# A change to a kernel

A Trainium2 kernel in raw Bass. Each change is traced through the code before it is run; then its result is given, and at the end why.

## The inputs

From the reference program:

~~~python
kernel_name = 'mk_recurrent_d1_jaxref_r2_12dc44'
~~~

The reference program's inputs, by name, type and shape:

~~~text
L0_attn_x: float32 [4, 1024, 1024]
L0_attn_qkv_w: float32 [3072, 1024]
L0_attn_qkv_norm_w: float32 [1024]
L0_attn_proj_w: float32 [1024, 1024]
L0_attn_proj_norm_w: float32 [1024]
L0_attn_norm_w: float32 [1024]
L0_attn_s: float32 [16]
L0_ffn_weight: float32 [1024, 1024]
L0_ffn_bias: float32 [1024]
~~~

## The kernel

This version passes the check below. Parts that the changes do not touch are left out, as marked.

~~~python
from contextlib import ExitStack
import concourse.bass as bass
from concourse import mybir
ALU = mybir.AluOpType
ACT = mybir.ActivationFunctionType
AX_X = mybir.AxisListType.X
F32 = mybir.dt.float32
F32R = mybir.dt.float32r
F16 = mybir.dt.float16
F8 = mybir.dt.float8e4
P = 128
BANK = 512
T = 128
CHUNKS = 2
BT = CHUNKS * T
# ... lines 16 to 23 left out
FFN, QKV, PROJ = 0, 1, 2
DMA = 16
def numbered(events):
    return {event: n + 1 for n, event in enumerate(events)}
def program(nc, x, qkv_w, proj_w, decay, ffn_w, ffn_b, norm_cols, out):
    batch, seq, C = x.shape
    H = decay.shape[0]
    D = C // H
    NCB = C // P
    HALF = C // BANK
    CPH = NCB // HALF
    NB = batch * seq // BT
    NCHUNK = seq // T
    assert 2 * D == P and T == P and C == HALF * BANK and seq % BT == 0 and HALF == CHUNKS == 2
    PR = NCB
    x_rows = x.rearrange("b n c -> (b n) c")
    out_rows = out.rearrange("b n c -> (b n) c")
    with ExitStack() as ctx:
# ... lines 42 to 45 left out
        def sem(name):
            return ctx.enter_context(nc.semaphore(name))
# ... lines 48 to 51 left out
        proj_q = sb("proj_q", [P, NCB, C], F8)
        xt = sb("xt", [P, 2, CHUNKS, C])
# ... lines 54 to 72 left out
        o_hi = sb("o_hi", [P, CHUNKS, PR, T], F16)
        o_lo = sb("o_lo", [P, CHUNKS, PR, T], F16)
        sb("raw_alone", [P, RAW * C - ARENA - C - CHUNKS * C - CHUNKS * C])
        gate_odd = sb("gate_odd", [P, CHUNKS, C])
        gates = (gate_even, gate_odd)
# ... lines 78 to 103 left out
        wscale = sb("wscale", [P, 12])
# ... lines 105 to 115 left out
        NG = 4
        ring = ps("ring", [P, NG, BANK])
# ... lines 118 to 122 left out
        s_cols = sem("cols_loaded")
        s_bias, s_stok = sem("bias_loaded"), sem("s_tok_loaded")
        s_bias_ps, s_bias_made, s_peak_ps = sem("bias_spread_ps"), sem("bias_made"), sem("peak_ps")
        s_ident, s_iota, s_cut = sem("ident_made"), sem("iotas_made"), sem("mask_cut")
        s_state0 = sem("state_zeroed")
        s_ones, s_peak = sem("constants_set"), sem("peak_taken")
        s_cols_made, s_neg, s_tables = sem("cols_made"), sem("decay_negated"), sem("tables_made")
        s_exps = sem("exponents_made")
        s_w = [sem(f"w_loaded{i}") for i in range(RAW + 2)]
        s_abs_dve, s_abs_act = sem("w_abs_dve"), sem("w_abs_act")
        s_round, s_wout = sem("w_rounded"), sem("w_out")
        s_tot, s_tot_ps, s_scale = sem("w_total"), sem("w_total_ps"), sem("w_scale")
        s_x = [[sem(f"x_loaded{k}{c}") for c in range(CHUNKS)] for k in range(2)]
        s_out = [[sem(f"out_stored{k}{c}") for c in range(CHUNKS)] for k in range(2)]
        s_stats, s_lnvar, s_rms, s_rho, s_amp, s_beta = (
            sem(n) for n in ("ln_stats", "ln_var", "ln_pow", "ln_rho", "ln_amp", "ln_beta"))
        s_y, s_yt, s_ahi, s_alo, s_bf, s_bhi, s_blo = (
            sem(n) for n in ("y_made", "y_turned", "a_hi_made", "a_lo_made", "b_full_made", "b_hi_made", "b_lo_made"))
        s_ffn, s_z, s_gate = sem("ffn_ps"), sem("z_made"), sem("gate_made")
        s_qk, s_q, s_k, s_vps, s_v = sem("qk_ps"), sem("q_made"), sem("k_made"), sem("v_ps"), sem("v_made")
        s_ql, s_kt, s_kl, s_kv = sem("q_decayed"), sem("k_turned"), sem("k_decayed"), sem("kv_ps_made")
        s_sd, s_st = sem("state_decayed"), sem("state_made")
        s_sc, s_scm, s_o = sem("scores_ps"), sem("scores_masked"), sem("o_ps_made")
        s_sq, s_ohi, s_olo, s_sqw, s_red = (
            sem(n) for n in ("sq_made", "o_hi_made", "o_lo_made", "sq_weighted", "sq_summed"))
        s_sqt, s_gvar, s_gpow, s_gamma = sem("sq_total_ps"), sem("gamma_var"), sem("gamma_pow"), sem("gamma_diag")
        s_sum_cols = sem("sum_cols_made")
        s_ow, s_spread, s_os = sem("o_weighted"), sem("gamma_spread_ps"), sem("o_scaled")
        s_pr, s_m, s_add = sem("proj_ps"), sem("gated"), sem("out_added")
        def chunk(i, c):
            return i * CHUNKS + c
        def is_first(g):
            return g % NCHUNK == 0
        def is_last(g):
            return g % NCHUNK == NCHUNK - 1
        def passes_on(g):
            return g - g // NCHUNK
        def takes_over(g):
            return g - (g + NCHUNK - 1) // NCHUNK
        def of_half(i, c, h):
            return chunk(i, c) * HALF + h + 1
        def of_ffn(i, c, h):
            return h * CHUNKS + c + 1 if i == 0 else of_half(i, c, h)
        def turns(i, c, again=False):
            return chunk(i, c) + (CHUNKS if again or i > 1 else 0)
        QKV_TILES = 3 * NCB
# ... lines 169 to 173 left out
        ffn_loads = [("ffn", t) for t in range(NCB)]
        qkv_loads = [("qkv", t) for t in (*range(NCB, QKV_TILES), *range(NCB))]
        proj_loads = [("proj", t) for t in (NCB - 2, NCB - 1, *range(2, NCB - 2), 0, 1)]
        loads = ffn_loads + qkv_loads + proj_loads
        in_slot = {s: [key for key in loads if slot_of[key] == s] for s in range(RAW + 2)}
        loaded_at = {key: DMA * (n + 1) for s in range(RAW + 2) for n, key in enumerate(in_slot[s])}
        last_in_slot = {key: in_slot[s][n - 1] if n else None for s in range(RAW + 2) for n, key in enumerate(in_slot[s])}
        qkv_order = [0, 1]
        for j in range(PR):
            qkv_order += [t for t in (2 * j + 2, 2 * j + 3) if t < 2 * NCB]
            if j >= 2:
                qkv_order.append(2 * NCB + j - 2)
        qkv_order += [QKV_TILES - 2, QKV_TILES - 1]
# ... lines 187 to 196 stand in the diff
        sum_col = {key: n for n, key in enumerate(ffn_loads + proj_loads + pairs)}
        N_SUMS = (NCB, len(pairs), NCB)
        N_MEAN = (NCB, QKV_TILES, NCB)
        FIRST = (0, 2 * NCB, NCB)
        CLIP = (0.0, QKV_CLIP, QKV_CLIP)
        means = [FFN, QKV, PROJ]
        tot_at = {which: n + 1 for n, which in enumerate(means)}
        SCALE_AT = {FFN: 0, QKV: 4, PROJ: 9}
        INV_FFN, FFN_SCALED, INV_QKV, ALPHA, INV_PROJ, OUT_SCALED = 3, 4, 7, 9, 12, 14
        ring_uses = [("y", 0, c, h) for c in range(CHUNKS) for h in range(HALF)]
# ... lines 207 to 210 left out
        for i in range(NB):
# ... lines 212 to 221 left out
            for c in range(CHUNKS):
                turned = "b" if i == 0 else "y"
                if i < 2:
                    ring_uses.append(("v", i, 1, c))
                else:
                    ring_uses.append(("ffn", i, c, 0))
                if c == 1:
                    ring_uses.append(("total", i, 0))
                if not is_last(chunk(i, c)):
# ... lines 231 to 238 stand in the diff
                    for h in range(HALF):
                        ring_uses += [(turned, i + 1, 0, h)] * (i + 1 < NB) + [("v", i, 1, h)] * (i > 1)
                else:
                    for h in range(HALF):
                        ring_uses += [(turned, i + 1, 1, h)] * (i + 1 < NB)
                        if i < 2 and h == 0:
                            ring_uses.append(("spread", i, 0))
                    for h in range(HALF):
# ... lines 247 to 253 stand in the diff
        def emptied(use):
            kind = use[0]
            if kind == "mean":
                return s_scale, SCALE_AT[use[1]] + 1
            if kind == "y":
                return s_alo, of_half(*use[1:])
            if kind == "b":
                return s_bf, of_half(*use[1:])
            if kind == "ffn":
# ... lines 263 to 271 left out
            if kind == "spread":
                return s_os, chunk(use[1], use[2]) + 1
            return s_m, of_half(*use[1:])
        def emptied_before(*use):
# ... lines 276 to 282 stand in the diff
            return sum(not summed_at_once(k) for k in range(g + 1))
        def b_of(i, c, half):
            if (i, c) == (0, 1):
                return mask[:, 1, half * CPH:(half + 1) * CPH, :]
            return b_full[:, half, :, :]
        def o_parts(i, c):
# ... lines 289 to 294 stand in the diff
            def free_bank(*use):
                if (by := emptied_before(*use)) is not None:
                    pe.wait_ge(*by)
                return bank_of(*use)
            def mean(which):
                if which == FFN:
                    pe.wait_ge(s_ones, 6)
                    to = ffn_total
                else:
                    to = ring[:, free_bank("mean", which), 0:1]
                pe.wait_ge(s_tot, tot_at[which])
# ... lines 306 to 311 stand in the diff
                              start=True, stop=True).then_inc(s_bias_ps, 1)
            def turn_peaks():
                pe.wait_ge(s_ident, 2)
                pe.wait_ge(s_peak, 1)
# ... lines 316 to 320 left out
            def turn_y(i, c, half, again=False):
                pe.wait_ge(s_y, turns(i, c, again) + 1)
                b = free_bank("b" if again else "y", i, c, half)
                for j in range(CPH):
                    cb = half * CPH + j
                    ins = pe.transpose(ring[:, b, j * P:(j + 1) * P], y[:, cb * P:(cb + 1) * P], ident[:, :])
                ins.then_inc(s_yt, 1)
            def ffn(i, c, half):
                ts = slice(c * T, (c + 1) * T)
                cs = slice(half * BANK, (half + 1) * BANK)
                if i == 0:
                    pe.wait_ge(s_wout, w_n["ffn", (half + 1) * CPH - 1])
                pe.wait_ge(s_alo, of_half(i, c, 1))
# ... lines 334 to 339 stand in the diff
                for cb in range(NCB):
                    for part in (a_hi, a_lo):
                        ins = pe.matmul(to, part[:, cb, ts], ffn_q[:, cb, cs],
# ... lines 343 to 355 stand in the diff
                                            start=(cb == 0 and part is b_hi), stop=(cb == NCB - 1 and part is b_lo))
                ins.then_inc(s_qk, 1)
            def project_v(i, c, half):
                ts = slice(c * T, (c + 1) * T)
                cs = slice(half * BANK, (half + 1) * BANK)
                if i == 0 and c == 0:
                    pe.wait_ge(s_wout, w_n["qkv", 2 * NCB + (half + 1) * CPH - 1])
                b = free_bank("v", i, c, half)
                for cb in range(NCB):
                    for part in (b_hi, b_lo):
                        ins = pe.matmul(ring[:, b, :], part[:, cb, ts],
                                        qkv_q[:, cb, 2 * C + half * BANK:2 * C + (half + 1) * BANK],
                                        start=(cb == 0 and part is b_hi), stop=(cb == NCB - 1 and part is b_lo))
                ins.then_inc(s_vps, 1)
            def scores(i, c):
                g = chunk(i, c)
                ts = slice(c * T, (c + 1) * T)
# ... lines 373 to 379 stand in the diff
                for half in range(HALF):
                    for j in range(CPH):
                        r = half * CPH + j
                        for e in range(2):
                            rows = slice(e * D, (e + 1) * D)
                            ins = pe.matmul(att_ps[:, 2 * half + e, j, :], k_t[rows, r, ts], q_t[rows, r, ts],
                                            start=True, stop=True)
                    ins.then_inc(s_sc, 1)
            def turn_k(i, c):
                for half in range(HALF):
                    b = free_bank("k", i, c, half)
                    for j in range(CPH):
                        ins = pe.transpose(ring[:, b, j * P:(j + 1) * P], k_t[:, half * CPH + j, c * T:(c + 1) * T],
                                           ident[:, :])
                    ins.then_inc(s_kt, 1)
            def update_state(i, c):
# ... lines 396 to 398 left out
                pe.wait_ge(s_v, of_half(i, c, 1))
                if n > 0:
                    pe.wait_ge(s_st, 2 * n)
                for r in range(PR):
                    for e in range(2):
                        hs = slice(r * P + e * D, r * P + (e + 1) * D)
                        ins = pe.matmul(kv_ps[e * D:(e + 1) * D, r, :], k_decay[:, hs], v_tok[:, c, hs],
                                        start=True, stop=True)
                ins.then_inc(s_kv, 1)
            def outputs(i, c, half):
# ... lines 409 to 414 left out
                if half == 0:
                    pe.wait_ge(s_v, of_half(i, c, 1))
                pe.wait_ge(s_scm, 2 * (n + 1))
                for j in range(CPH):
# ... lines 419 to 424 left out
                    for e in range(2):
                        ins = pe.matmul(att_ps[e * D:(e + 1) * D, half, j, :],
# ... lines 427 to 429 left out
                ins.then_inc(s_o, 1)
            def output_scale(i, c):
                b = free_bank("total", i, c)
                if summed_at_once(chunk(i, c)):
                    pe.wait_ge(s_sq, HALF * (chunk(i, c) + 1))
                    pe.wait_ge(s_sum_cols, 2)
                    for r in range(PR):
                        ins = pe.matmul(ring[:, b, 0:2], sq[:, 0, r, :], sum_cols[:, r, :],
                                        start=r == 0, stop=r == PR - 1)
                    ins.then_inc(s_sqt, 1)
                    return
                pe.wait_ge(s_red, sums(chunk(i, c)))
                for kind in range(2):
                    ins = pe.matmul(ring[:, b, kind:kind + 1], sq_sum[:, c, kind, :], mean_w[:, :],
                                    start=True, stop=True)
                ins.then_inc(s_sqt, 1)
            def spread_gamma(i, c):
                pe.wait_ge(s_gamma, chunk(i, c) + 1)
                b = free_bank("spread", i, c)
                pe.matmul(ring[:, b, 0:T], mean_sq[:, :], diag[:, c, :], start=True, stop=True).then_inc(s_spread, 1)
            def project_out(i, c, half):
# ... lines 451 to 466 stand in the diff
                if i < 2:
                    project_v(i, 1, c)
                else:
                    ffn(i, c, 0)
                if c == 1:
                    output_scale(i, 0)
                if not is_last(g):
# ... lines 474 to 481 stand in the diff
                        spread_gamma(i, 0)
                    if more:
                        turn_y(i + 1, 1, 0, again=i == 0)
                    if i < 2:
                        spread_gamma(i, 0)
                    if more:
                        turn_y(i + 1, 1, 1, again=i == 0)
# ... lines 489 to 492 left out
                if c == 0:
                    for half in range(HALF):
                        if more:
                            turn_y(i + 1, 0, half, again=i == 0)
                        if i > 1:
                            project_v(i, 1, half)
                else:
                    project_out(i, 0, 0)
# ... lines 501 to 508 stand in the diff
            turn_y(0, 1, 0)
            turn_y(0, 1, 1)
            spread_peaks()
            mean(FFN)
            spread_bias()
            ffn(0, 0, 0)
            ffn(0, 1, 0)
            ffn(0, 0, 1)
            turn_y(1, 0, 0)
            turn_y(1, 0, 1)
            ffn(0, 1, 1)
            turn_y(1, 1, 0)
# ... lines 521 to 528 stand in the diff
            mean(PROJ)
            project_v(0, 0, 1)
            for i in range(NB):
                if i > 0:
                    for j in range(PR):
# ... lines 534 to 536 left out
                        if j == 2:
                            spread_gamma(i - 1, 1)
                        if j in (4, 6):
                            project_out(i - 1, 1, j // 2 - 2)
                    project_v(i, 0, 0)
# ... lines 542 to 549 stand in the diff
                for tile in tiles:
                    dve.wait_ge(s_w[slot_of[tile]], loaded_at[tile])
                slot = slot_of[tiles[0]]
                of = raw_tile(slot) if len(tiles) == 1 else raw[:, slot:slot + 2, :].rearrange("p s n -> p (s n)")
                dve.tensor_reduce(wsum[:, col:col + 1], of, AX_X, ALU.add,
                                  apply_absolute_value=True).then_inc(s_abs_dve, 1)
            def mean(which):
                first, n, at = FIRST[which], N_MEAN[which], SCALE_AT[which]
                dve.wait_ge(s_abs_dve, sum_dve[{FFN: ffn_loads[-2], QKV: pairs_dve[-1], PROJ: proj_loads[-1]}[which]])
                if which != PROJ:
                    dve.wait_ge(s_abs_act, sum_act[{FFN: ffn_loads[-1], QKV: pairs_act[-1]}[which]])
                dve.tensor_reduce(wtot[:, which:which + 1], wsum[:, first:first + N_SUMS[which]], AX_X,
                                  ALU.add).then_inc(s_tot, 1)
# ... lines 563 to 565 left out
                dve.tensor_scalar(scale, total, 1.0 / (n * P), CLIP[which],
                                  ALU.mult, ALU.max).then_inc(s_scale, 1)
                dve.wait_ge(s_scale, at + 1)
                dve.tensor_scalar(inv, scale, FFN_EPS if which == FFN else 0.0, None, ALU.add).then_inc(s_scale, 1)
                dve.wait_ge(s_scale, at + 2)
                dve.reciprocal(inv, inv).then_inc(s_scale, 1)
            def round_weights(key):
                which = {"ffn": FFN, "qkv": QKV, "proj": PROJ}[key[0]]
                slot = slot_of[key]
                if key in (ffn_loads[0], ("qkv", qkv_order[0]), proj_loads[0]):
                    dve.wait_ge(s_scale, {FFN: INV_FFN, QKV: INV_QKV, PROJ: INV_PROJ}[which])
                dve.wait_ge(s_w[slot], loaded_at[key])
                dve.tensor_scalar(raw_tile(slot), raw_tile(slot), wscale[:, 2 * which + 1:2 * which + 2], MAGIC,
                                  ALU.mult, ALU.add).then_inc(s_round, 1)
            def take_peaks():
                dve.wait_ge(s_cols, DMA)
                dve.tensor_reduce(peak[:, 0:2], cols[:, 0:3:2, :], AX_X, ALU.max,
                                  apply_absolute_value=True).then_inc(s_peak, 1)
            def join_peaks():
# ... lines 585 to 590 left out
                dve.tensor_scalar(peak[0:2, 8:10], ident[0:2, 0:2], peak[0:2, 7:8], float(C),
                                  ALU.mult, ALU.mult).then_inc(s_peak, 1)
            def channel_weights():
# ... lines 594 to 598 left out
                dve.tensor_scalar(cols[:, 0, :], cols[:, 0, :], peak[:, 4:5], None, ALU.mult).then_inc(s_cols_made, 1)
            def output_weights():
                dve.tensor_scalar(cols[:, 2, :], cols[:, 2, :], peak[:, 5:6], float(D) ** -0.5,
                                  ALU.mult, ALU.mult).then_inc(s_cols_made, 1)
                dve.wait_ge(s_cols_made, 2)
                dve.tensor_tensor(cols[:, 2, :], cols[:, 2, :], cols[:, 1, :], ALU.mult).then_inc(s_cols_made, 1)
                dve.wait_ge(s_cols_made, 3)
                dve.tensor_tensor(cols[:, 1, :], cols[:, 1, :], cols[:, 1, :], ALU.mult).then_inc(s_cols_made, 1)
                dve.memset(sum_cols[:, :, 0:1], 1.0 / C).then_inc(s_sum_cols, 1)
                dve.wait_ge(s_cols_made, 4)
                dve.tensor_scalar(sum_cols[:, :, 1:2], cols[:, 1, :].unsqueeze(2), 1.0 / C, None,
                                  ALU.mult).then_inc(s_sum_cols, 1)
            def negate_decay():
                dve.wait_ge(s_iota, 3)
                dve.tensor_scalar(diff, diff, 0.0, None, ALU.max).then_inc(s_neg, 1)
                dve.wait_ge(s_stok, DMA)
                by_side = s_tok[:, :].rearrange("p (r e) -> p e r", e=2)
                for e in range(2):
                    rows = slice(e * D, (e + 1) * D)
                    dve.tensor_scalar(s_pair[rows, :], by_side[rows, e, :], -1.0, None, ALU.mult).then_inc(s_neg, 1)
                dve.wait_ge(s_neg, 3)
                dve.tensor_scalar(s_tok[:, :], s_tok[:, :], -1.0, None, ALU.mult).then_inc(s_neg, 1)
            def norm_stats(i, c):
# ... lines 622 to 625 left out
                for half in range(HALF):
                    ins = dve.bn_stats(k[:, 6 * half:6 * half + 6], src[:, half * BANK:(half + 1) * BANK])
# ... lines 628 to 636 left out
            def normalise(i, c, again=False):
                g = chunk(i, c)
                n = turns(i, c, again)
                k = ln[:, (i % 2) * CHUNKS + c, :]
                dve.wait_ge(s_rho, g + 1)
                if n > 0:
                    dve.wait_ge(s_yt, HALF * n)
                if again and c == 0:
                    dve.wait_ge(s_wout, w_n[proj_loads[0]])
                dve.tensor_scalar(y[:, :], xt[:, i % 2, c, :], k[:, 12:13], k[:, 20:21],
                                  ALU.subtract, ALU.mult).then_inc(s_y, 1)
# ... lines 648 to 675 left out
            def ffn_bias(i, c, half):
                cs = slice(half * BANK, (half + 1) * BANK)
                dve.wait_ge(s_ffn, of_ffn(i, c, half))
                if half == 0:
                    dve.wait_ge(s_beta, chunk(i, c) + 1)
                    if i > 1:
                        dve.wait_ge(s_add, of_half(i - 2, c, 1))
                if (i, c, half) == (0, 0, 0):
                    dve.wait_ge(s_bias_made, HALF)
                if (i, c, half) == (1, 0, 0):
                    dve.wait_ge(s_wout, w_n["qkv", NCB + 1])
                bank = att_bank(HALF * c + half) if early_bank(i, c, half) else ring[:, bank_of("ffn", i, c, half), :]
                dve.scalar_tensor_tensor(
                    out=gates[i % 2][:, c, cs], in0=bank,
                    scalar=ln[:, (i % 2) * CHUNKS + c, 22:23], in1=bias[:, cs],
                    op0=ALU.mult, op1=ALU.add).then_inc(s_z, 1)
            def mask_scores(i, c):
# ... lines 693 to 696 left out
                for half in range(HALF):
# ... lines 698 to 700 left out
                    for e in range(2):
                        dve.tensor_tensor(scores_m[:, half, e, :, :], att_ps[:, 2 * half + e, :, :],
                                          mask[:, e, half * CPH:(half + 1) * CPH, :], ALU.mult).then_inc(s_scm, 1)
            def decay_k(i, c):
                n = passes_on(chunk(i, c))
                heads = 2 * CPH
                for half in range(HALF):
# ... lines 708 to 712 left out
                    dve.tensor_tensor(
# ... lines 714 to 716 left out
                        ALU.mult).then_inc(s_kl, 1)
            def add_state(i, c):
# ... lines 719 to 728 left out
                for e in range(2):
                    rows, cs = slice(e * D, (e + 1) * D), slice(e * D, (e + 1) * D)
# ... lines 731 to 733 left out
                    else:
                        dve.tensor_tensor(to, to, kv_ps[rows, :, :], ALU.add).then_inc(s_st, 1)
            def weight_o(i, c, half):
# ... lines 737 to 742 left out
                else:
                    dve.wait_ge(s_olo, g)
                dve.tensor_tensor(ow[:, hs, :], att_ps[:, half, :, :], over_tokens(cols[:, 2, hs], T),
                                  ALU.mult).then_inc(s_ow, 1)
            def scale_o(i, c):
# ... lines 748 to 751 left out
                for rs in o_parts(i, c):
                    dve.tensor_tensor(ow[:, rs, :], ow[:, rs, :], spread.to_broadcast([P, rs.stop - rs.start, T]),
                                      ALU.mult).then_inc(s_os, 1)
            def split_o(i, c):
                for n, rs in enumerate(o_parts(i, c)):
                    dve.wait_ge(s_ohi, chunk(i, c) + n + 1)
                    dve.tensor_tensor(o_lo[:, c, rs, :], ow[:, rs, :], o_hi[:, c, rs, :], ALU.subtract).then_inc(s_olo, 1)
            def output_scale(i, c):
# ... lines 760 to 763 left out
                dve.tensor_scalar(k[:, 0:1], bank[:, 0:1], NORM_EPS, None, ALU.add).then_inc(s_gvar, 1)
                dve.wait_ge(s_gvar, 2 * g + 1)
                dve.scalar_tensor_tensor(out=k[:, 1:2], in0=k[:, 0:1], scalar=F32_EPS, in1=bank[:, 1:2],
                                         op0=ALU.mult, op1=ALU.add).then_inc(s_gvar, 1)
            def gate_out(i, c, half):
                n = of_half(i, c, half)
                cs = slice(half * BANK, (half + 1) * BANK)
                dve.wait_ge(s_pr, n)
                if n == 1:
                    dve.wait_ge(s_scale, OUT_SCALED)
                dve.wait_ge(s_gate, n)
                gate = gates[i % 2][:, c, cs]
# ... lines 776 to 798 stand in the diff
                    scale_o(i, 0)
                    if i == 0:
                        take_b(1, 1, 0)
                    elif more:
# ... lines 803 to 830 left out
            dve.memset(mean_w[:, :], 1.0 / C).then_inc(s_ones, 1)
# ... lines 832 to 834 left out
            dve.memset(mean_sq[:, :], 1.0 / C).then_inc(s_ones, 1)
# ... lines 836 to 848 left out
            dve.wait_ge(s_scale, INV_FFN)
            dve.tensor_scalar(wscale[:, 6:7], wscale[:, 0:1], 1.0 / Y_SCALE, None, ALU.mult).then_inc(s_scale, 1)
# ... lines 851 to 862 left out
            ffn_bias(0, 1, 0)
            sum_rows(pairs_dve[0])
            split_a(1, 0, 0)
            split_a(1, 0, 1)
            normalise(1, 1)
            ffn_bias(0, 0, 1)
            sum_rows(pairs_dve[1])
# ... lines 870 to 877 stand in the diff
            dve.wait_ge(s_scale, INV_QKV + 1)
            dve.tensor_scalar(wscale[:, 7:8], wscale[:, 8:9], 1.0 / Y_SCALE, None, ALU.mult).then_inc(s_scale, 1)
# ... lines 880 to 887 stand in the diff
            dve.wait_ge(s_scale, INV_PROJ)
            dve.tensor_tensor(wscale[:, 9:10], wscale[:, 4:5], peak[:, 3:4], ALU.mult).then_inc(s_scale, 1)
            dve.wait_ge(s_scale, INV_PROJ + 1)
            dve.tensor_scalar(wscale[:, 10:11], wscale[:, 9:10], 1.0 / O_SCALE, None, ALU.mult).then_inc(s_scale, 1)
            for key in proj_loads:
                round_weights(key)
            for i in range(NB):
                if i > 0:
# ... lines 896 to 898 left out
                    gate_out(i - 1, 1, 0)
                    gate_out(i - 1, 1, 1)
                if 0 < i < NB - 1:
                    norm_stats(i + 1, 0)
# ... lines 903 to 910 stand in the diff
                for tile in tiles:
                    act.wait_ge(s_w[slot_of[tile]], loaded_at[tile])
                if n > 1:
                    act.wait_ge(s_abs_act, n - 1)
                slot = slot_of[tiles[0]]
                of = raw_tile(slot) if len(tiles) == 1 else raw[:, slot:slot + 2, :].rearrange("p s n -> p (s n)")
                act.activation(junk[:, 0:C * len(tiles)], of, ACT.Abs,
                               accum_out=wsum[:, col:col + 1]).then_inc(s_abs_act, 1)
            def weights_out(kind, t):
# ... lines 920 to 923 left out
                act.wait_ge(s_round, n)
                act.activation(dest[:, :, t * P:(t + 1) * P],
                               raw_tile(slot_of[kind, t]).rearrange("p (j o) -> p j o", j=NCB),
                               ACT.Sign, bias=neg_magic[:, 0:1], saturate=False).then_inc(s_wout, 1)
            def take_bias():
                for half in range(HALF):
                    act.wait_ge(s_bias_ps, half + 1)
                    act.activation(bias[:, half * BANK:(half + 1) * BANK], att_bank(half), ACT.Copy,
                                   scale=float(C)).then_inc(s_bias_made, 1)
# ... lines 933 to 943 left out
            def high_a(i, c, half):
# ... lines 945 to 947 left out
                if i > 0:
                    act.wait_ge(s_ffn, of_ffn(i - 1, c, 1))
                act.activation(a_hi[:, hs, ts], bank, ACT.Copy).then_inc(s_ahi, 1)
            def high_b(i, c, half):
                hs, ts = slice(half * CPH, (half + 1) * CPH), slice(c * T, (c + 1) * T)
                act.wait_ge(s_bf, of_half(i, c, half))
                if i > 0:
                    act.wait_ge(s_vps, of_half(i - 1, c, 1))
                act.activation(b_hi[:, hs, ts], b_of(i, c, half), ACT.Copy).then_inc(s_bhi, 1)
            def silu(i, c, half):
                n = of_half(i, c, half)
                cs = slice(half * BANK, (half + 1) * BANK)
                act.wait_ge(s_z, of_ffn(i, c, half))
                gate = gates[i % 2][:, c, cs]
                act.activation(gate, gate, ACT.Silu).then_inc(s_gate, 1)
            def qk_out(i, j):
                b = bank_of("qk", i, j)
                act.wait_ge(s_qk, PR * i + j + 1)
                if i == 0 and j == 0:
                    act.wait_ge(s_scale, ALPHA)
# ... lines 968 to 970 left out
                if j < CPH:
                    r = 2 * j
                    if i == 0:
                        act.wait_ge(s_wout, w_n["qkv", (Q_OFF + r * BT) // C])
                    elif j == 0:
                        act.wait_ge(s_ql, HALF * takes_over(chunk(i, 0)))
                    act.activation(q_t[:, r:r + 2, :], bank, ACT.Copy, scale=wscale[:, 7:8]).then_inc(s_q, 1)
                else:
                    r = 2 * j - PR
                    if i == 0:
                        act.wait_ge(s_wout, w_n["qkv", (K_OFF + r * BT) // C])
                    elif j == CPH:
                        act.wait_ge(s_kt, HALF * passes_on(chunk(i, 0)))
                    act.activation(k_t[:, r:r + 2, :], bank, ACT.Copy, scale=wscale[:, 7:8]).then_inc(s_k, 1)
# ... lines 985 to 1008 left out
            def attention(i, c):
                more = i + 1 < NB
# ... lines 1011 to 1093 left out
        def gpsimd_program(pool):
# ... lines 1095 to 1111 left out
            def ffn_scale(i, c):
                g = chunk(i, c)
                k = ln[:, (i % 2) * CHUNKS + c, :]
                if g == 0:
                    pool.wait_ge(s_scale, FFN_SCALED)
                pool.wait_ge(s_amp, g + 1)
                pool.tensor_tensor(k[:, 22:23], k[:, 21:22], wscale[:, 6:7], ALU.mult).then_inc(s_beta, 1)
            def decay_q(i, c, half):
# ... lines 1120 to 1129 left out
                pool.tensor_tensor(q_decay[:, hs, :], q_t[:, hs, c * T:(c + 1) * T], lam_q[:, hs, :],
                                   ALU.mult).then_inc(s_ql, 1)
            def decay_state(i, c):
# ... lines 1133 to 1138 left out
                for e in range(2):
                    rows, cs = slice(e * D, (e + 1) * D), slice(e * D, (e + 1) * D)
                    pool.tensor_tensor(state[rows, (n + 1) % 2, :, cs], state[rows, n % 2, :, cs],
                                       lam_T[rows, :].unsqueeze(2).to_broadcast([D, PR, D]), ALU.mult).then_inc(s_sd, 1)
                    pool.wait_ge(s_sd, 2 * (n - g // NCHUNK - 1) + e + 1)
            def sum_squares(i, c):
# ... lines 1145 to 1151 left out
                pool.tensor_tensor(sq[:, 1, :, :], sq[:, 0, :, :], over_tokens(cols[:, 1, :], T),
                                   ALU.mult).then_inc(s_sqw, 1)
                for step, m in enumerate((PR // 2, PR // 4)):
                    pool.wait_ge(s_sqw, 3 * n + step + 1)
                    pool.tensor_tensor(sq[:, :, 0:m, :], sq[:, :, 0:m, :], sq[:, :, m:2 * m, :],
                                       ALU.add).then_inc(s_sqw, 1)
                if g >= CHUNKS:
                    pool.wait_ge(s_sqt, g - CHUNKS + 1)
                pool.wait_ge(s_sqw, 3 * (n + 1))
                pool.tensor_tensor(sq_sum[:, c, :, :], sq[:, :, 0, :], sq[:, :, 1, :], ALU.add).then_inc(s_red, 1)
            def output_scale(i, c):
# ... lines 1163 to 1167 left out
                if g >= CHUNKS:
                    pool.wait_ge(s_spread, g - CHUNKS + 1)
                pool.tensor_scalar(diag[:, c, :], ident[:, :], k[:, 2:3], O_SCALE * C, ALU.mult, ALU.mult).then_inc(s_gamma, 1)
            def add_out(i, c, half):
                cs = slice(half * BANK, (half + 1) * BANK)
                o = xt[:, i % 2, c, cs]
                pool.wait_ge(s_m, of_half(i, c, half))
                pool.tensor_tensor(o, o, gates[i % 2][:, c, cs], ALU.add).then_inc(s_add, 1)
            def attention(i, c):
                g = chunk(i, c)
                more = i + 1 < NB
                if not is_first(g) and not is_last(g):
                    decay_state(i, c)
                if c == 0:
                    if more and i > 0:
                        norm_scale(i + 1, 1)
                    decay_q(i, 1, 0)
                    decay_q(i, 1, 1)
                else:
# ... lines 1187 to 1195 stand in the diff
            pool.affine_select(out=ident[:, :], in_=ident[:, :], compare_op=ALU.not_equal, fill=1.0, base=0,
                               pattern=[[-1, P]], channel_multiplier=1).then_inc(s_ident, 1)
            pool.iota(diff, pattern=[[1, T]], base=0, channel_multiplier=-1,
                      allow_small_or_imprecise_dtypes=True).then_inc(s_iota, 1)
            pool.iota(t_row, pattern=[[1, T]], base=0, channel_multiplier=0,
# ... lines 1201 to 1213 left out
            pool.wait_ge(s_blo, of_half(0, 1, 1))
            heads = s_tok[:, :].rearrange("p (r e) -> p e r", e=2)
            for e in range(2):
                pool.tensor_tensor(mask[:, e, :, :], diff.unsqueeze(1).to_broadcast([P, PR, T]),
                                   heads[:, e, :].unsqueeze(2).to_broadcast([P, PR, T]), ALU.mult).then_inc(s_exps, 1)
            pool.tensor_tensor(lam_q[:, :, :], t_row.unsqueeze(1).to_broadcast([P, PR, T]),
                               over_tokens(s_pair[:, :], T), ALU.mult).then_inc(s_exps, 1)
# ... lines 1221 to 1223 left out
            pool.wait_ge(s_wout, w_n["qkv", QKV_TILES - 1])
            pool.memset(state, 0.0).then_inc(s_state0, 1)
            for i in range(NB):
                if i > 0:
                    output_scale(i - 1, 1)
                    add_out(i - 1, 1, 0)
                    add_out(i - 1, 1, 1)
                    decay_q(i, 0, 0)
                    decay_q(i, 0, 1)
                if 0 < i < NB - 1:
# ... lines 1234 to 1241 stand in the diff
                if last is not None:
                    sync.wait_ge(s_wout, w_n[last])
                elif slot == RAW:
                    sync.wait_ge(s_yt, HALF * turns(1, 1) + HALF)
                elif slot == RAW + 1:
                    sync.wait_ge(s_blo, of_half(0, 1, 1))
                w = {"ffn": ffn_w, "qkv": qkv_w, "proj": proj_w}[kind]
                sync.dma_start(raw_tile(slot), w[t * P:(t + 1) * P, :]).then_inc(s_w[slot], DMA)
            def load_x(i, c):
                row = (i * CHUNKS + c) * T
                if i >= 2:
                    sync.wait_ge(s_out[i % 2][c], DMA * (i // 2))
                sync.dma_start(xt[:, i % 2, c, :], x_rows[row:row + T, :]).then_inc(s_x[i % 2][c], DMA)
# ... lines 1255 to 1263 stand in the diff
                sync.dma_start(out_rows[row:row + T, :], xt[:, i % 2, c, :]).then_inc(s_out[i % 2][c], DMA)
                if i + 2 < NB:
                    load_x(i + 2, c)
            load_x(0, 0)
            load_x(0, 1)
            for kind, t in ffn_loads:
# ... lines 1270 to 1272 left out
            for kind, t in qkv_loads:
                load_weights(kind, t)
            for kind, t in proj_loads:
                load_weights(kind, t)
            for i in range(NB):
                if i > 0:
                    store(i - 1, 1)
                store(i, 0)
# ... lines 1281 to 1287 stand in the diff
        gpsimd_program(nc.gpsimd)
        sync_program(nc.sync)
def laid_out(inputs):
    import numpy as np
# ... lines 1292 to 1305 left out
def kernel(**inputs):
# ... lines 1307 to 1310 left out
    for name, a in laid_out(inputs).items():
        arrays[f"in_{name}"] = a
        args.append(nc.dram_tensor(f"in_{name}", a.shape, mybir.dt.from_np(a.dtype), kind="ExternalInput").ap())
    args.append(nc.dram_tensor("out_0", arrays["in_x"].shape, F32, kind="ExternalOutput").ap())
# ... lines 1315 to 1317 left out
~~~

## The check

Each version is built for the chip and then run in the instruction-level simulator with its race detector on. The run must end, and the outputs must be finite and agree with the reference within bounds. A version can fail by a data race, a semaphore race, a deadlock, NaN or inf, wrong values, a read of memory that it has not written, or a refusal by the build. The simulator fills memory that was never written with NaN and refuses most reads of bytes that still belong to an earlier tile. The race detector takes semaphore waits and drains, with what follows from them, as order. Queue order serves between TensorE's matmuls and transposes, except in the row-tile case below; on another engine it does not order a compute instruction's write after an earlier compute instruction's read, whatever the distance. It also counts as data races, when nothing orders them, two engines on one PSUM bank and 32-partition quadrant, reads included; two matmuls from different row tiles of one tiling mode into one bank and quadrant; and two Pool instructions in which different Q7 cores both read or both write the same 16 partitions, the cores being counted from each operand's start partition. A wait on an engine's compute instruction covers its earlier compute instructions. Most reads of SBUF or PSUM bytes last written under another tensor's name are refused, padding included.

## Change 1, to the kernel above

~~~diff
--- before.py
+++ after.py
@@ -187,10 +187,11 @@
         w_order = ffn_loads + [("qkv", t) for t in qkv_order] + proj_loads
         w_n = numbered(w_order)
         TABLES = 5
-        pairs = [("pair", n) for n in range(QKV_TILES // 2)]
-        tiles_of = {pairs[n]: (qkv_loads[2 * n], qkv_loads[2 * n + 1]) for n in range(QKV_TILES // 2)}
-        tiles_of.update({key: (key,) for key in ffn_loads + proj_loads})
-        pairs_dve = [pairs[n] for n in (3, 6, 8, 11)]
+        pairs = [("pair", n) for n in range(QKV_TILES // 2 - 1)]
+        tiles_of = {pair: (qkv_loads[2 * n], qkv_loads[2 * n + 1]) for n, pair in enumerate(pairs)}
+        pairs += qkv_loads[-2:]
+        tiles_of.update({key: (key,) for key in ffn_loads + qkv_loads[-2:] + proj_loads})
+        pairs_dve = [pairs[n] for n in (3, 6, 8, 12)]
         pairs_act = [pair for pair in pairs if pair not in pairs_dve]
         sum_act = numbered(ffn_loads[1::2] + pairs_act)
         sum_dve = numbered(ffn_loads[0::2] + pairs_dve + proj_loads)
@@ -231,8 +232,6 @@
                     ring_uses += [("k", i, c, 0), ("k", i, c, 1)]
                 if i > 1:
                     ring_uses.append(("ffn", i, c, 1))
-                elif (i, c) == (0, 0):
-                    ring_uses.append(("ffn", 1, 1, 1))
                 if c == 1 and i > 1:
                     ring_uses.append(("spread", i, 0))
                 if c == 0:
@@ -247,7 +246,7 @@
                         ring_uses.append(("proj", i, 0, h))
                         if i == NB - 1:
                             ring_uses.append(("spread" if h else "total", NB - 1, 1))
-        ring_uses += [("proj", NB - 1, 1, 0), ("proj", NB - 1, 1, 1)]
+        ring_uses += [("proj", NB - 1, 1, h) for h in range(HALF + 1)]
         ring_n = {use: n for n, use in enumerate(ring_uses)}
         def bank_of(*use):
             return ring_n[use] % NG
@@ -276,7 +275,7 @@
             n = ring_n[use]
             return emptied(ring_uses[n - NG]) if n >= NG else None
         def early_bank(i, c, half):
-            return i == 1 and (c, half) != (1, 1)
+            return i == 1
         def summed_at_once(g):
             return g in (chunk(0, 0), chunk(1, 0), chunk(NB - 1, 1))
         def sums(g):
@@ -289,6 +288,7 @@
             if (i, c) == (NB - 1, 1):
                 return slice(0, CPH), slice(CPH, PR)
             return (slice(0, PR),)
+        LAST_COLUMNS = (slice(0, BANK), slice(BANK, BANK + BANK // 2), slice(BANK + BANK // 2, C))
         def over_tokens(col, n):
             return col.unsqueeze(2).to_broadcast([P, col.shape[1], n])
         def tensor_program(pe):
@@ -306,6 +306,7 @@
                 pe.matmul(to, mean_sq[:, :], wtot[:, which:which + 1], start=True, stop=True).then_inc(s_tot_ps, 1)
             def spread_bias():
                 pe.wait_ge(s_ones, 6)
+                pe.wait_ge(s_round, w_n["ffn", 1])
                 pe.wait_ge(s_bias, DMA)
                 for half in range(HALF):
                     pe.matmul(att_bank(half), mean_sq[0:1, :], bias_row[:, half * BANK:(half + 1) * BANK],
@@ -334,6 +335,8 @@
                 if early_bank(i, c, half):
                     if half == 0 and c == 0:
                         pe.wait_ge(s_bias_made, HALF)
+                    if half == 1 and c == 1:
+                        pe.wait_ge(s_scale, SCALE_AT[FFN] + 1)
                     to = att_bank(HALF * c + half)
                 else:
                     to = ring[:, free_bank("ffn", i, c, half), :]
@@ -343,13 +346,13 @@
                                         start=(cb == 0 and part is a_hi), stop=(cb == NCB - 1 and part is a_lo))
                 ins.then_inc(s_ffn, 1)
             def project_qk(i, j):
-                if i == 0:
-                    pe.wait_ge(s_wout, w_n["qkv", 2 * j + 1])
                 if j == 0:
                     pe.wait_ge(s_blo, of_half(i, 1, 1))
                 b = free_bank("qk", i, j)
                 for e in range(2):
                     o = (2 * j + e) * P
+                    if i == 0:
+                        pe.wait_ge(s_wout, w_n["qkv", 2 * j + e])
                     for cb in range(NCB):
                         for part in (b_hi, b_lo):
                             ins = pe.matmul(ring[:, b, e * BT:(e + 1) * BT], qkv_q[:, cb, o:o + P], part[:, cb, :],
@@ -373,7 +376,7 @@
                 pe.wait_ge(s_q, CPH * (i + 1))
                 pe.wait_ge(s_k, CPH * (i + 1))
                 if g == 0:
-                    pe.wait_ge(s_z, of_ffn(1, 1, 0))
+                    pe.wait_ge(s_z, of_ffn(1, 1, 1))
                 else:
                     pe.wait_ge(s_sq, HALF * g)
                     pe.wait_ge(s_st, 2 * passes_on(g))
@@ -451,16 +454,27 @@
                 cs = slice(half * BANK, (half + 1) * BANK)
                 if (i, c, half) == (0, 0, 0):
                     pe.wait_ge(s_wout, w_n["proj", NCB - 1])
-                last = (i, c) == (NB - 1, 1)
                 pe.wait_ge(s_olo, chunk(i, c) + 1)
                 b = free_bank("proj", i, c, half)
                 for cb in range(NCB):
-                    if last and half == 0 and cb == CPH:
-                        pe.wait_ge(s_olo, chunk(i, c) + 2)
+                    if (i, c, half, cb) == (NB - 1, 0, 1, CPH):
+                        spread_gamma(i, 1)
                     for part in (o_hi, o_lo):
                         ins = pe.matmul(ring[:, b, :], part[:, c, cb, :], proj_q[:, cb, cs],
                                         start=(cb == 0 and part is o_hi), stop=(cb == NCB - 1 and part is o_lo))
                 ins.then_inc(s_pr, 1)
+            def project_out_last():
+                i, c = NB - 1, 1
+                for n, cs in enumerate(LAST_COLUMNS):
+                    pe.wait_ge(s_olo, chunk(i, c) + 1)
+                    b = free_bank("proj", i, c, n)
+                    for cb in range(NCB):
+                        if n == 0 and cb == CPH:
+                            pe.wait_ge(s_olo, chunk(i, c) + 2)
+                        for part in (o_hi, o_lo):
+                            ins = pe.matmul(ring[:, b, 0:cs.stop - cs.start], part[:, c, cb, :], proj_q[:, cb, cs],
+                                            start=(cb == 0 and part is o_hi), stop=(cb == NCB - 1 and part is o_lo))
+                    ins.then_inc(s_pr, 1)
             def attention(i, c):
                 g = chunk(i, c)
                 scores(i, c)
@@ -474,8 +488,6 @@
                     turn_k(i, c)
                 if i > 1:
                     ffn(i, c, 1)
-                elif (i, c) == (0, 0):
-                    ffn(1, 1, 1)
                 more = i + 1 < NB
                 if c == 1:
                     if i > 1:
@@ -501,8 +513,6 @@
                     if not more:
                         output_scale(i, 1)
                     project_out(i, 0, 1)
-                    if not more:
-                        spread_gamma(i, 1)
             turn_y(0, 0, 0)
             turn_y(0, 0, 1)
             turn_peaks()
@@ -521,8 +531,9 @@
             turn_y(1, 1, 1)
             ffn(1, 0, 0)
             ffn(1, 0, 1)
+            ffn(1, 1, 0)
             mean(QKV)
-            ffn(1, 1, 0)
+            ffn(1, 1, 1)
             for j in range(PR):
                 project_qk(0, j)
             project_v(0, 0, 0)
@@ -542,8 +553,7 @@
                     project_v(i, 0, 1)
                 attention(i, 0)
                 attention(i, 1)
-            project_out(NB - 1, 1, 0)
-            project_out(NB - 1, 1, 1)
+            project_out_last()
         def vector_program(dve):
             def sum_rows(key):
                 col, tiles = sum_col[key], tiles_of[key]
@@ -776,23 +786,33 @@
                 dve.scalar_tensor_tensor(out=gate, in0=ring[:, bank_of("proj", i, c, half), :],
                                          scalar=wscale[:, 10:11], in1=gate,
                                          op0=ALU.mult, op1=ALU.mult).then_inc(s_m, 1)
+            def gate_last(n, cs):
+                gate, o = gates[(NB - 1) % 2][:, 1, cs], xt[:, (NB - 1) % 2, 1, cs]
+                first = of_half(NB - 1, 1, 0)
+                dve.wait_ge(s_pr, first + n)
+                dve.wait_ge(s_gate, first + 1)
+                dve.scalar_tensor_tensor(out=gate, in0=ring[:, bank_of("proj", NB - 1, 1, n), 0:cs.stop - cs.start],
+                                         scalar=wscale[:, 10:11], in1=gate, op0=ALU.mult, op1=ALU.mult).then_inc(s_m, 1)
+                dve.wait_ge(s_m, first + n)
+                dve.tensor_tensor(o, o, gate, ALU.add).then_inc(s_add, 1)
             def attention(i, c):
                 g = chunk(i, c)
                 more = i + 1 < NB
                 mask_scores(i, c)
                 if i > 1:
                     ffn_bias(i, c, 0)
+                if c == 1 and i < 2:
+                    normalise(i + 1, 1, again=i == 0)
                 if c == 1:
                     output_scale(i, 0)
                 if not is_last(g):
                     decay_k(i, c)
                 if (i, c) == (0, 0):
-                    ffn_bias(1, 1, 1)
                     normalise(1, 0, again=True)
                 elif more and c == 0:
                     norm_stats(i + 1, 1)
-                if more and c == 1:
-                    normalise(i + 1, 1, again=i == 0)
+                if more and c == 1 and i > 1:
+                    normalise(i + 1, 1)
                 if i > 1:
                     ffn_bias(i, c, 1)
                 if c == 1:
@@ -870,8 +890,8 @@
             split_a(1, 1, 0)
             split_a(1, 1, 1)
             ffn_bias(0, 1, 1)
-            sum_rows(pairs_dve[2])
-            sum_rows(pairs_dve[3])
+            for key in pairs_dve[2:]:
+                sum_rows(key)
             mean(QKV)
             dve.wait_ge(s_scale, INV_QKV)
             dve.tensor_tensor(wscale[:, 8:9], wscale[:, 2:3], peak[:, 2:3], ALU.mult).then_inc(s_scale, 1)
@@ -880,8 +900,9 @@
             for t in qkv_order:
                 round_weights(("qkv", t))
             output_weights()
-            for c, half in ((0, 0), (0, 1), (1, 0)):
-                ffn_bias(1, c, half)
+            for c in range(CHUNKS):
+                for half in range(HALF):
+                    ffn_bias(1, c, half)
             for key in proj_loads:
                 sum_rows(key)
             mean(PROJ)
@@ -903,8 +924,8 @@
                     normalise(i + 1, 0)
                 attention(i, 0)
                 attention(i, 1)
-            gate_out(NB - 1, 1, 0)
-            gate_out(NB - 1, 1, 1)
+            for n, cs in enumerate(LAST_COLUMNS):
+                gate_last(n, cs)
         def scalar_program(act):
             def sum_rows(key):
                 col, n, tiles = sum_col[key], sum_act[key], tiles_of[key]
@@ -1187,9 +1208,9 @@
                     sum_squares(i, 0)
                     output_scale(i, 0)
                     sum_squares(i, 1)
-                    add_out(i, 0, 0)
                     if not more:
                         output_scale(i, 1)
+                    add_out(i, 0, 0)
                     add_out(i, 0, 1)
             pool.memset(ident[:, :], 0.0).then_inc(s_ident, 1)
             pool.wait_ge(s_ident, 1)
@@ -1234,8 +1255,6 @@
                     norm_scale(i + 1, 0)
                 attention(i, 0)
                 attention(i, 1)
-            add_out(NB - 1, 1, 0)
-            add_out(NB - 1, 1, 1)
         def sync_program(sync):
             def load_weights(kind, t):
                 slot, last = slot_of[kind, t], last_in_slot[kind, t]
@@ -1255,9 +1274,8 @@
             def store(i, c):
                 row = (i * CHUNKS + c) * T
                 if (i, c) == (NB - 1, 1):
-                    for half in range(HALF):
-                        cs = slice(half * BANK, (half + 1) * BANK)
-                        sync.wait_ge(s_add, of_half(i, c, half))
+                    for n, cs in enumerate(LAST_COLUMNS):
+                        sync.wait_ge(s_add, of_half(i, c, 0) + n)
                         sync.dma_start(out_rows[row:row + T, cs], xt[:, i % 2, c, cs]).then_inc(s_out[i % 2][c], DMA)
                     return
                 sync.wait_ge(s_add, of_half(i, c, 1))
@@ -1281,7 +1299,7 @@
             store(NB - 1, 1)
             for k in range(2):
                 for c in range(CHUNKS):
-                    sync.wait_ge(s_out[k][c], DMA * (NB // 2 + ((k, c) == (1, 1))))
+                    sync.wait_ge(s_out[k][c], DMA * (NB // 2 + 2 * ((k, c) == (1, 1))))
         tensor_program(nc.tensor)
         vector_program(nc.vector)
         scalar_program(nc.scalar)
~~~

### Trace

1. Hunks in order.
- `pairs`: 11 QKV pairs plus two single tiles; `pairs_dve` (3, 6, 8, 12). Touches wsum columns, s_abs_dve, s_abs_act.
- ring_uses: ("ffn",1,1,1) removed; three final "proj" uses.
- `early_bank`: all of i == 1 uses att banks.
- `LAST_COLUMNS`: 512, 256 and 256 columns.
- spread_bias: a wait on s_round. ffn: a wait on s_scale at (1,1,1). project_qk: the wait on s_wout split per tile. scores: s_z one higher.
- project_out: spread_gamma(NB-1,1) inside; new project_out_last.
- PE program: ffn(1,1,1) moved early, mean(QKV) moved.
- DVE: gate_last replaces the last gate_out and also adds to xt, incrementing s_add; normalise moved; ffn_bias(1,1,1) moved.
- Pool: output_scale(i,1) ahead of add_out(i,0,0) in the last batch; the last two add_out calls removed.
- Sync: three stores for the last chunk, final s_out count +2.

2. Weight sums. With HALF 2 and BANK 512, C is 1024, NCB 8 and QKV_TILES 24. The pairs list has 11 + 2 = 13 keys, tiles 0 to 21 paired and 22, 23 single. sum_col runs ffn 0–7, proj 8–15, then 16–28; FIRST[QKV] is 16 and N_SUMS 13, so the reduce covers all. pairs_dve[-1] is key 12, pairs_act[-1] key 11, so each wait covers the last sum of its engine. The single tile takes the `raw_tile(slot)` branch on both engines. The declared width of wsum is in a left-out line; no guess is made.

3. Bias and early banks. ffn(1,1,1) goes to att_bank(3). The printed order on PE is ffn(1,1,0), mean(QKV), ffn(1,1,1). s_ffn count is of_ffn(1,1,1) = 3*2+1+1 = 8, in the order DVE consumes: (0,0), (0,1), (1,0), (1,1). The wait `pe.wait_ge(s_scale, SCALE_AT[FFN] + 1)` asks for 1, reached before the QKV mean. spread_bias waits for s_round 2. Whether those rounds precede the bias consumption on DVE is in lines 851–862, which are left out. Scores at g == 0 wait for s_z 8, which covers the last reader of att_bank(3), the DVE ffn_bias(1,1,1).

4. project_qk. Tile 2j needs s_wout `w_n["qkv", 2j]`, tile 2j+1 its own. The second wait comes before the second tile's matmuls. Both halves write the same bank, disjoint columns 0–255 and 256–511; each accumulation finishes before the next starts, so a cleared written-bit costs nothing, as the Trainium skill's PSUM page describes for first_mm clearing bits but not data.

5. Moved normalise. For i = 0 it is normalise(1,1,again), with n = turns(1,1,True) = 3+2 = 5, so s_yt ≥ 10: first-pass turns give 8 and turn_y(1,0,0..1, again) in PE's attention(0,0) gives 10. Those need normalise(1,0,again), done in DVE attention(0,0). PE does not need the later DVE instructions for them beyond ring banks emptied earlier. For i = 1, n = turns(2,1) = 5+2 = 7, s_yt ≥ 14, given by the turns in attention(1,0). No cycle shows in the printed lines.

6. Last projection on PE. The nested spread_gamma follows ("proj",NB-1,0,1) in ring order, as the list has it, and uses another bank, so the interrupted accumulation is untouched. It waits for s_gamma, from pool's output_scale(NB-1,1), now ahead of both add_outs. Does pool wait for something DVE does only after gate_out(NB-1,0,1)? DVE lines 803–830 are left out; the question stays open.

7. gate_last. With g the last chunk, first = of_half(NB-1,1,0) = 2g+1. Part n waits s_pr ≥ 2g+1+n, and PE increments three times: 2g+1, 2g+2, 2g+3. The s_gate wait is 2g+2, both halves. s_m ≥ 2g+1+n covers its own product before the add reads `gate`. One PSUM input per instruction, the other in SBUF; the add has both inputs in SBUF starting at partition 0. Legal.

8. s_add counts. Before the last chunk, pool's add_out made every increment. add_out(NB-1,0,0) brings it to 2g-1, add_out(NB-1,0,1) to 2g, where g is the last chunk. Sync's store(NB-1,0) waits `sync.wait_ge(s_add, of_half(i, c, 1))`, which is (g-1)*2+2 = 2g. Then the last store waits 2g+1, 2g+2, 2g+3. The increments after 2g now come from DVE: `dve.tensor_tensor(o, o, gate, ALU.add).then_inc(s_add, 1)`.

9. Is DVE's first s_add increment ordered after pool's add_out(NB-1,0,1)? What gate_last waits for: s_pr (PE), s_gate (ACT), s_m (DVE itself). PE's project_out_last waits s_olo (DVE split_o), ring banks emptied by s_m and s_gvar, and s_spread's chain goes back to s_gamma. s_gamma for (NB-1,1) comes from pool's output_scale(i,1). In the new pool order this is `output_scale(i, 1)`, `add_out(i, 0, 0)`, `add_out(i, 0, 1)`. A wait on the s_gamma increment covers pool's earlier instructions, not the two add_outs after it.

10. Could another line order them? add_out(NB-1,0,1) is pool's final instruction in the printed program: the loop ends with attention(i, 1), and the two trailing add_outs are removed. So its only published effect is s_add itself. Printed s_add waits are ffn_bias, for batch i-2, and sync's stores. DVE never waits for s_add at 2g; sync reports to nobody on s_out except itself, for load_x and the end. No chain can therefore run from pool's last increments to DVE's.

11. Consequence. Pool may be at 2g-2, with both add_outs pending on a slow pool, while DVE finishes two parts and brings s_add to 2g. store(NB-1,0) would then start on xt chunk 0 before pool has added the gate. Likewise `s_add ≥ 2g+1` can be met by two pool and one DVE increments or by one pool and two DVE. The architecture page of the Trainium skill states that engines run independently and synchronise only through semaphores, so the usual timing gives no order. The waits can be met by different sets of increments, whatever the schedule actually taken.

12. Rest. Final s_out for (1,1): NB//2 - 1 earlier stores plus 3 equals NB//2 + 2; the constant agrees. The three column ranges tile 0–1023.

13. Weighing. The open questions of steps 2, 3 and 6 rest on unseen lines. The shared s_add is certain from printed lines: two engines increment it unordered, and sync's waits near the end cannot tell them apart. The data race on xt is its consequence, since only that wait orders the store after pool's add. The forecast is a report of a semaphore race on s_add.

Verdict before the run: it fails with a semaphore race (chance of passing: 7 in 100).

### Result

The version failed with a semaphore race.

~~~text
SemaphoreRace: DVE (I-13309) increments semaphore 202:out_added from 62 to 63 and is not ordered after SP (I-16013)'s wait for it >= 62, which can be met by Pool (I-15833) (incremented it to 61), Pool (I-15835) (incremented it to 62) and also by Pool (I-15833) (incremented it to 61) and this update: on hardware the wait may pass after either.
~~~

## Trying a fix

Steps 9 to 11 found this fault. Pool's 61 and 62 are `add_out(NB - 1, 0, 0)` and `add_out(NB - 1, 0, 1)`; DVE's 63 is the first add in `gate_last`; SP's wait for 62 is in `store(NB - 1, 0)`. DVE must count Pool's 62 before adding its own.

~~~diff
--- before.py
+++ after.py
@@ -795,4 +795,6 @@
                                          scalar=wscale[:, 10:11], in1=gate, op0=ALU.mult, op1=ALU.mult).then_inc(s_m, 1)
                 dve.wait_ge(s_m, first + n)
+                if n == 0:
+                    dve.wait_ge(s_add, first - 1)
                 dve.tensor_tensor(o, o, gate, ALU.add).then_inc(s_add, 1)
             def attention(i, c):
~~~

With `first` at 63, DVE waits for 62, which only Pool's increments can now supply. DVE's 63 to 65 then follow everything that SP's wait for 62 counts. Pool's two adds need `s_m` 61 and 62, which DVE's `gate_out` for chunk 0 gives earlier, so no cycle shows. The SP waits for 63 to 65 follow one engine's order. A data race or wrong value hidden behind this report, in left-out lines, is the remaining risk and looks small. Chance of passing: 88 in 100.

The patched version passed the check.

The pass confirms that this one wait removes the reported race; it does not test the change's other hunks alone, and the patched version was not run on a chip. It cures the fault. DVE's first add in `gate_last` gives up its overlap with Pool's last two adds. That DVE's `gate_out` for chunk 0 comes earlier rests on left-out lines, which the forecast does not say.

## Why change 1 failed

A wait for a count is safe from an increment ordered after the wait, or after the increments that the wait counted. The message names the first order as missing; the passing patch supplied the second. Before the change, Pool alone incremented `s_add`, in its own order.

A chip could be harmed: engines synchronise only through semaphores, so the DMA could read the `xt` row before Pool's second add lands. The bad output itself was not run.

The trace in hindsight. The forecast was right, and steps 8 to 11 decided it. Step 2 is false in "tiles 0 to 21 paired and 22, 23 single": those are positions in `qkv_loads`, whose last two entries are tiles 6 and 7. The count of 13 keys still holds. Step 13's data race on `xt` was not reported; in the patched version DVE cannot supply a count that stands in for Pool's second add. The later pass settles, for the simulator only, the doubts that steps 2, 3 and 6 left to unseen lines: the width of `wsum`, the rounding before the bias, and a cycle through Pool.

To carry over. When work moves to another engine but keeps incrementing the old semaphore, check, for each wait near the changeover, whether the new engine's first increment is ordered after the old engine's increments that the wait counts, or after the wait itself; if neither holds, a wait for less than the sum of both engines' increments may be met in two ways.
